# Start-up of the attention kernel: head 0's weight loads in per-tile pieces, a reordered A fold, and a smaller warm-up operand cleared by VectorE

A Trainium2 kernel in raw Bass, reviewed for correctness before it was run.

## The reference

~~~python
import numpy as np
import jax
import jax.numpy as jnp
def _softmax(x, axis=-1):
    return jax.nn.softmax(x, axis=axis)
def _gelu(x):
    return jax.nn.gelu(x, approximate=True)
def _silu(x):
    return jax.nn.silu(x)
def _sigmoid(x):
    return jax.nn.sigmoid(x)
def _layernorm(x, axis=-1, eps=1e-05):
    m = jnp.mean(x, axis=axis, keepdims=True)
    v = jnp.var(x, axis=axis, keepdims=True)
    return (x - m) / jnp.sqrt(v + eps)
def _scatter_add(tgt, idx, src, axis=0):
    return tgt.at[idx].add(src)
def _segment_sum(src, seg, n):
    return jax.ops.segment_sum(src, seg, n)
kernel_name = 'mk_xattn_seq_d1_seqx_r4_bcb896'
def setup_inputs(seed: int=0):
    np.random.seed(seed)
    _w = jnp.asarray
    def _rec_inputs():
        import jax
        import jax.numpy as jnp
        _rk = jax.random.key(seed)
        x = -0.0009896 + 1 * jax.random.normal(jax.random.fold_in(_rk, 1), (8, 256, 256), jnp.float32)
        _lenS = 256 - jax.random.randint(jax.random.fold_in(_rk, 7), (8,), 0, max(1, 256 // 4) + 1, jnp.int32)
        _lenS2 = 256 - jax.random.randint(jax.random.fold_in(_rk, 8), (8,), 0, max(1, 256 // 4) + 1, jnp.int32)
        _ctx_768P = jax.random.normal(jax.random.fold_in(_rk, 11), (8, 16, 192), jnp.float32)
        _ctx_768c = jax.random.dirichlet(jax.random.fold_in(_rk, 511), 0.3 * jnp.ones((16,), jnp.float32), (8, 256))
        _ctx_768t = jnp.einsum('bsk,bkd->bsd', _ctx_768c, _ctx_768P)
        _ctx_768t = _ctx_768t * jax.lax.rsqrt(jnp.mean(jnp.square(_ctx_768t)) + 1e-12) * 0.953939
        ctx_768 = 0.00095986 + 0.999812 * (_ctx_768t + 0.3 * jax.random.normal(jax.random.fold_in(_rk, 611), (8, 256, 192), jnp.float32))
        _validS = jnp.arange(256)[None, :] < _lenS[:, None]
        _validS2 = jnp.arange(256)[None, :] < _lenS2[:, None]
        _causal = jnp.tril(jnp.ones((256, 256), dtype=bool))
        mask_BxS2_if1 = jnp.where(jnp.ones((8, 256), dtype=bool), 1, 0).astype(jnp.int32)
        return (x, ctx_768, mask_BxS2_if1)
    x, ctx_768, mask_BxS2_if1 = _rec_inputs()
    def _L0_xattn_setup():
        import jax, jax.numpy as jnp
        import numpy as np
        import math
        H = 8
        D = 256
        D_I = 256
        D_L = 192
        EPS = 1e-05
        key = jax.random.key(seed)
        ks = jax.random.split(key, 8)
        B, NQ, NK = (8, 196, 128)
        img_embed = jax.random.normal(ks[0], (B, NQ, D_I), dtype=jnp.float32)
        sent_embed = jax.random.normal(ks[1], (B, NK, D_L), dtype=jnp.float32)
        atten_mask = jnp.ones((B, NK), dtype=jnp.int32)
        Wq = jax.random.normal(ks[2], (D_I, H * D), dtype=jnp.float32) * (1.0 / math.sqrt(D_I))
        Wk = jax.random.normal(ks[3], (D_L, H * D), dtype=jnp.float32) * (1.0 / math.sqrt(D_L))
        Wv = jax.random.normal(ks[4], (D_L, H * D), dtype=jnp.float32) * (1.0 / math.sqrt(D_L))
        Wo = jax.random.normal(ks[5], (H * D, D_I), dtype=jnp.float32) * (1.0 / math.sqrt(H * D))
        gamma = jnp.ones((D_I,), dtype=jnp.float32)
        beta = jnp.zeros((D_I,), dtype=jnp.float32)
        return {'img_embed': img_embed, 'sent_embed': sent_embed, 'atten_mask': atten_mask, 'Wq': Wq, 'Wk': Wk, 'Wv': Wv, 'Wo': Wo, 'gamma': gamma, 'beta': beta}
    _L0_xattn_all = _L0_xattn_setup()
    _L0_xattn_in = {k: v for k, v in _L0_xattn_all.items() if k in ('Wq', 'Wk', 'Wv', 'Wo', 'gamma', 'beta')}
    del _L0_xattn_all
    return {'x': x, 'ctx_768': ctx_768, 'mask_BxS2_if1': mask_BxS2_if1, 'L0_xattn_Wq': _L0_xattn_in['Wq'], 'L0_xattn_Wk': _L0_xattn_in['Wk'], 'L0_xattn_Wv': _L0_xattn_in['Wv'], 'L0_xattn_Wo': _L0_xattn_in['Wo'], 'L0_xattn_gamma': _L0_xattn_in['gamma'], 'L0_xattn_beta': _L0_xattn_in['beta']}
def reference(x, ctx_768, mask_BxS2_if1, L0_xattn_Wq, L0_xattn_Wk, L0_xattn_Wv, L0_xattn_Wo, L0_xattn_gamma, L0_xattn_beta):
    import jax
    import jax.numpy as jnp
    def _L0_xattn_ref(img_embed, sent_embed, atten_mask, Wq, Wk, Wv, Wo, gamma, beta):
        import jax, jax.numpy as jnp
        import numpy as np
        import math
        H = 8
        D = 256
        D_I = 256
        D_L = 192
        EPS = 1e-05
        B = img_embed.shape[0]
        Q = (img_embed @ Wq).reshape(B, -1, H, D).transpose(0, 2, 1, 3)
        K = (sent_embed @ Wk).reshape(B, -1, H, D).transpose(0, 2, 1, 3)
        V = (sent_embed @ Wv).reshape(B, -1, H, D).transpose(0, 2, 1, 3)
        score = jnp.einsum('bhqd,bhkd->bhqk', Q, K) / math.sqrt(D)
        mask = (atten_mask != 0)[:, None, None, :]
        score = jnp.where(mask, score, -jnp.inf)
        attn = jax.nn.softmax(score, axis=-1)
        ctx = jnp.einsum('bhqk,bhkd->bqhd', attn, V).reshape(B, -1, H * D)
        out = ctx @ Wo + img_embed
        mu = jnp.mean(out, axis=-1, keepdims=True)
        var = jnp.var(out, axis=-1, keepdims=True)
        return (out - mu) * jax.lax.rsqrt(var + EPS) * gamma + beta
    x = _L0_xattn_ref(x, ctx_768, mask_BxS2_if1, L0_xattn_Wq, L0_xattn_Wk, L0_xattn_Wv, L0_xattn_Wo, L0_xattn_gamma, L0_xattn_beta)
    return x
_drawn_inputs = setup_inputs
def setup_inputs(seed=0):
    import zlib
    import numpy as np
    out = dict(_drawn_inputs(seed))
    spreads = {'L0_xattn_gamma': (1.0, 0.2), 'L0_xattn_beta': (0.0, 0.1)}
    factors = {}
    for name, (base, spread) in spreads.items():
        noise = np.random.default_rng([zlib.crc32(name.encode()), seed]).standard_normal(out[name].shape)
        drawn = base * np.exp(spread * noise) if base else spread * noise
        out[name] = jnp.asarray(drawn.astype(out[name].dtype))
    for name, factor in factors.items():
        out[name] = (out[name] * factor).astype(out[name].dtype)
    return out
~~~

## The kernel before

This version passed the check below.

Parts that the change does not touch are left out, as marked.

~~~python
from contextlib import ExitStack
import numpy as np
import concourse.bass as bass
from concourse import mybir
F32 = mybir.dt.float32
F32R = mybir.dt.float32r
I32 = mybir.dt.int32
ALU = mybir.AluOpType
ACT = mybir.ActivationFunctionType
P = 128
B = 8
S = 256
KV = 256
H = 8
D = 256
DI = 256
DL = 192
EPS = 1e-5
SCALE = 1.0 / D ** 0.5
UP = DL - P
PAIRS = H // 2
STEPS = B * PAIRS
QT = S // P
KT = KV // P
IT = DI // P
DT = D // P
PW = 2 * P + 2 * UP
MASKED = -3.0e38
WARMING = 4
LAG = 3
OUT_LAG = LAG + 1
SQ = 32
SQUARES = KV // SQ
ROWS = P // SQ
APART = 16
def attention_kernel(nc, xT, x, ctxT, ctx, mask, wqT, wkT, wvT, wo, gamma, beta, out, scratch):
    es = ExitStack()
    with es:
        def sb(name, shape, dt=F32):
            return es.enter_context(nc.sbuf_tensor(name, shape, dt))
        def bank(name, shape):
            return es.enter_context(nc.psum_tensor(name, shape, F32))
        def sem(name):
            return es.enter_context(nc.semaphore(name))
        wq_raw = sb("wq_raw", [P, H * DT, DI])
        wk_raw = sb("wk_raw", [P, H * DT, DL])
        wv_raw = sb("wv_raw", [P, H * DT, DL])
        wo_raw = sb("wo_raw", [P, H * DT, DI])
        A_hi = sb("A_hi", [P, IT, PAIRS * PW], F32R)
        A_lo = sb("A_lo", [P, IT, PAIRS * PW], F32R)
        ctxL_hi = sb("ctxL_hi", [P, KT, P], F32R)
        ctxL_lo = sb("ctxL_lo", [P, KT, P], F32R)
        ctxU = sb("ctxU", [P, KT, 2 * UP], F32R)
        tL_hi = sb("tL_hi", [P, 2, S], F32R)
        tL_lo = sb("tL_lo", [P, 2, S], F32R)
        tU_hi = sb("tU_hi", [P, S], F32R)
        tU_lo = sb("tU_lo", [P, S], F32R)
        eps_col = sb("eps_col", [P, QT])
        power_col = sb("power_col", [P, QT])
        gL_hi = sb("gL_hi", [P, 2, S + APART], F32R)[:, :, 0:S]
        gL_lo = sb("gL_lo", [P, 2, S + APART], F32R)[:, :, 0:S]
        gU = sb("gU", [P, 2, S + APART], F32R)[:, :, 0:S]
        xT_hi = sb("xT_hi", [P, IT, S], F32R)
        xT_lo = sb("xT_lo", [P, IT, S], F32R)
        ctxT_hi = sb("ctxT_hi", [P, 2, KV], F32R)
        ctxT_lo = sb("ctxT_lo", [P, 2, KV], F32R)
        CL_hi = sb("CL_hi", [P, H, DI], F32R)
        CL_lo = sb("CL_lo", [P, H, DI], F32R)
        CU_hi = sb("CU_hi", [P, PAIRS, DI], F32R)
        CU_lo = sb("CU_lo", [P, PAIRS, DI], F32R)
        pT_hi = [sb(f"pT_hi{n}", [P, KT, 2, S], F32R) for n in range(2)]
        pT_lo = [sb(f"pT_lo{n}", [P, KT, 2, S], F32R) for n in range(2)]
        gamma_sb = sb("gamma_sb", [P, DI])
        beta_sb = sb("beta_sb", [P, DI])
        ident = sb("ident", [P, P])
        zeros = sb("zeros", [P, DI])
        xT_raw = sb("xT_raw", [P, IT, S])
        ctxT_raw = sb("ctxT_raw", [P, 2, KV])
        ctx_raw = sb("ctx_raw", [P, KT, DL])
        mask_raw = sb("mask_raw", [P, KV], I32)
        mask_low = sb("mask_low", [P, KV])
        mask_bias = sb("mask_bias", [P, KV])
        x_res = sb("x_res", [P, QT, DI])
        neg_scores = sb("neg_scores", [P, 2 * QT, KV])
        probs = [sb(f"probs{n}", [P, 2 * QT, KV]) for n in range(2)]
        squares = sb("squares", [P, SQUARES, 2 * QT, SQ])
        pT_raw = [sb(f"pT_raw{n}", [P, KT, ROWS, 2 * QT, SQ]) for n in range(2)]
        tU_moved = sb("tU_moved", [P, S])
        tU = sb("tU", [P, S])
        y = sb("y", [P, QT, DI])
        y_scaled = sb("y_scaled", [P, QT, DI])
        y_out = sb("y_out", [P, QT, DI])
        y_last = neg_scores[:, 0:QT, :]
        stats = sb("stats", [P, QT, 6])
        mean_var = sb("mean_var", [P, QT, 2])
        neg_max = sb("neg_max", [P, 2 * QT])
        row_sum = sb("row_sum", [P, 2 * QT])
        inv_sum = sb("inv_sum", [P, 2 * QT])
        var_eps = sb("var_eps", [P, QT])
        rstd = sb("rstd", [P, QT])
        score_bank = [bank("score_bank0", [P, QT, KV]), bank("score_bank1", [P, QT, KV])]
        tL_bank = bank("tL_bank", [P, 2, S])
        tU_bank = bank("tU_bank", [P, 2, S])
        gL_bank = bank("gL_bank", [P, 2, S])
        gU_bank = bank("gU_bank", [P, 2, S])
        out_bank = bank("out_bank", [P, QT, DI])
        spare_bank = bank("spare_bank", [P, 2, S])
        fold_banks = [spare_bank, out_bank, tL_bank, tU_bank]
# ... lines 109 to 112 left out
        def places(name, t):
            if not (isinstance(t, int) and t == STEPS - 2):
                return {"tL": (tL_bank, tL_hi[:], tL_lo[:]),
                        "tU": (tU_bank, tU_hi[:], tU_lo[:])}[name]
            return {"tL": (score_bank[0], xT_hi[:], xT_lo[:]),
                    "tU": (score_bank[1], gU[:, 0, :], gU[:, 1, :])}[name]
        def output(t, q):
            if q == 0 and isinstance(t, int) and t >= STEPS - PAIRS:
                return spare_bank[:].rearrange("p a c -> p (a c)")[:, 0:DI]
            return out_bank[:, q, :]
        q_head_in = [sem(f"q_head_in{h}") for h in range(2)]
# ... lines 124 to 177 left out
        def batch_of(src, b):
            if isinstance(b, int):
                return src[b]
            return src[bass.ds(b, 1)].rearrange("o p a c -> p (o a) c")
        @block.sync
        def _(sp):
            def load_xT(b):
                sp.dma_start(xT_raw[:], batch_of(xT, b)).then_inc(xT_in, 16)
            def load_ctxT(b):
                sp.dma_start(ctxT_raw[:], batch_of(ctxT, b)).then_inc(ctxT_in, 16)
            def load_ctx(b):
                sp.dma_start(ctx_raw[:], batch_of(ctx, b)).then_inc(ctx_in, 16)
            def load_x_res(b):
                sp.dma_start(x_res[:], batch_of(x, b)).then_inc(x_res_in, 16)
            def load_mask(b):
                src = mask[b:b + 1] if isinstance(b, int) else mask[bass.ds(b, 1)]
                sp.dma_start(mask_raw[:], src.broadcast_to((P, KV))).then_inc(mask_in, 16)
            def store_out(b):
                sp.wait_ge(y_out_done, QT * b + QT)
                sp.dma_start(batch_of(out, b), y_out[:]).then_inc(out_stored, 16)
            sp.sem_inc(out_stored, 16)
            for j in range(PAIRS):
                if j > 0:
                    tiles = slice(2 * j * DT, 2 * (j + 1) * DT)
                    sp.dma_start(wk_raw[:, tiles], wkT[:, tiles]).then_inc(q_weights_in[j], 16)
                    sp.dma_start(wq_raw[:, tiles], wqT[:, tiles]).then_inc(q_weights_in[j], 16)
                else:
                    for h in range(2):
                        tiles = slice(h * DT, (h + 1) * DT)
                        sp.dma_start(wk_raw[:, tiles], wkT[:, tiles]).then_inc(q_head_in[h], 16)
                    load_xT(0)
            load_ctxT(0)
            load_mask(0)
            load_ctx(0)
            for j in range(PAIRS):
                tiles = slice(2 * j * DT, 2 * (j + 1) * DT)
                sp.dma_start(wv_raw[:, tiles], wvT[:, tiles]).then_inc(o_weights_in[j], 16)
                sp.dma_start(wo_raw[:, tiles], wo[:, tiles]).then_inc(o_weights_in[j], 16)
            load_x_res(0)
            sp.dma_start(gamma_sb[:], gamma.broadcast_to((P, DI))).then_inc(affine_in, 16)
            sp.dma_start(beta_sb[:], beta.broadcast_to((P, DI))).then_inc(affine_in, 16)
            def load_ahead(b):
                sp.wait_ge(xT_split, b)
                load_xT(b)
                sp.wait_ge(ctxT_split, b)
                load_ctxT(b)
                sp.wait_ge(mask_lowered, b)
                load_mask(b)
            def load_ctx_ahead(b):
                sp.wait_ge(ctx_split, 2 * b)
                load_ctx(b)
            def load_residual(b):
                sp.wait_ge(out_bank_read, b + 1)
                load_x_res(b)
            def carry_squares(t, j, raw_free=True):
                sp.wait_ge(squares_done, 2 * t + 2)
                sp.dma_start(scratch[j].rearrange("i c k jj r -> (i c) (k jj r)"),
                             squares[:].rearrange("p s n r -> p (s n r)")).then_inc(squares_stored, 16)
                sp.wait_ge(squares_stored, 16 * t + 16)
                if raw_free:
                    sp.wait_ge(pT_split, 2 * (t - 2) + 2)
                for jj in range(ROWS):
                    sp.dma_start(pT_raw[j % 2][SQ * jj:SQ * (jj + 1)].rearrange("c k i n r -> c k i (n r)"),
                                 scratch[j][:, :, :, jj, :].rearrange("i c k r -> c k i r")).then_inc(pT_in[j % 2], 16)
            load_ahead(1)
# ... lines 243 to 247 left out
            carry_squares(4, 0)
            with sp.Fori(1, B - 1) as b:
                load_ahead(b + 1)
                carry_squares(PAIRS * b + 1, 1)
                carry_squares(PAIRS * b + 2, 2)
                carry_squares(PAIRS * b + 3, 3)
                load_ctx_ahead(b + 1)
                load_residual(b)
                carry_squares(PAIRS * b + 4, 0)
                store_out(b - 1)
            carry_squares(STEPS - 3, 1)
            load_residual(B - 1)
            store_out(B - 2)
            for q in range(QT):
                sp.wait_ge(y_out_done, QT * (B - 1) + 1 + q)
                sp.dma_start(out[B - 1][:, q, :], y_last[:, q, :]).then_inc(out_stored, 16)
            sp.wait_ge(out_stored, 16 * (B + QT))
        @block.tensor
        def _(pe):
            def split_products(into, pairs, first=True, last=True, shared=False):
                for n, (stationary, moving) in enumerate(pairs):
                    ins = nc.tensor.matmul(into, stationary, moving, start=first and n == 0,
                                           stop=last and n == len(pairs) - 1, skip_group_check=shared)
                return ins
            def fold_A(h):
                if h < 2:
                    pe.wait_ge(q_head_in[h], 32)
                elif h % 2 == 0:
                    pe.wait_ge(q_weights_in[h // 2], 32)
                if h >= len(fold_banks):
                    pe.wait_ge(A_split, 2 * (h - len(fold_banks)) + 2)
                dst = fold_banks[h % len(fold_banks)][:].rearrange("p a c -> p (a c)")
                for i in range(IT):
                    for d in range(DT):
                        ins = nc.tensor.matmul(dst[:, i * DL:(i + 1) * DL],
                                               wq_raw[:, h * DT + d, i * P:(i + 1) * P],
                                               wk_raw[:, h * DT + d, :], start=d == 0, stop=d == DT - 1)
                ins.then_inc(A_product, 1)
            def fold_C(j):
                pe.wait_ge(o_weights_in[j], 32)
                if j == 0:
                    pe.wait_ge(A_split, 2 * H)
                if j >= 2:
                    pe.wait_ge(C_split, 2 * (PAIRS - 1 - j) + 2)
                lower, upper = fold_C_banks(j)
                for hh in range(2):
                    h = 2 * j + hh
                    for d in range(DT):
                        ins = nc.tensor.matmul(lower[:, hh, :], wv_raw[:, h * DT + d, 0:P],
                                               wo_raw[:, h * DT + d, :], start=d == 0, stop=d == DT - 1)
                ins.then_inc(C_product, 1)
                for hh in range(2):
                    h = 2 * j + hh
                    for d in range(DT):
                        ins = nc.tensor.matmul(upper[hh * UP:(hh + 1) * UP, 0, :],
                                               wv_raw[:, h * DT + d, P:DL],
                                               wo_raw[:, h * DT + d, :], start=d == 0, stop=d == DT - 1)
                ins.then_inc(C_product, 1)
            def query_products(t, j, b):
                if j == 0:
                    pe.wait_ge(xT_split, b + 1)
                col = j * PW
                def tile(into, at):
                    pairs = []
                    for i in range(IT):
                        hi, lo = A_hi[:, i, at:at + P], A_lo[:, i, at:at + P]
                        pairs += [(hi, xT_hi[:, i, :]), (hi, xT_lo[:, i, :]), (lo, xT_hi[:, i, :])]
# ... lines 315 to 318 left out
            def scores(t, j, b, heads=(0, 1)):
                if j == 0:
                    pe.wait_ge(ctxT_split, b + 1)
                for hh in heads:
                    if hh == 0:
                        pe.wait_ge(g_hi_done, 3 * t + 3)
                        pe.wait_ge(g_split, 3 * t + 2)
                    for q in range(QT):
                        rows = slice(q * P, (q + 1) * P)
                        hi, lo, up = gL_hi[:, hh, rows], gL_lo[:, hh, rows], gU[:, hh, rows]
                        split_products(score_bank[hh][:, q, :],
                                       [(up, ctxT_hi[:, 1, :]), (up, ctxT_lo[:, 1, :]),
                                        (hi, ctxT_hi[:, 0, :]), (hi, ctxT_lo[:, 0, :])], last=False)
                        if hh == 0 and q == 0:
                            pe.wait_ge(g_split, 3 * t + 3)
                        ins = split_products(score_bank[hh][:, q, :], [(lo, ctxT_hi[:, 0, :])], first=False)
                    ins.then_inc(scores_done, 1)
            def transposes(t):
                for hh in range(2):
                    pe.wait_ge(probs_done, 2 * t + 1 + hh)
                    if t == STEPS - 1:
                        pe.wait_ge(pT_split, 2 * t - 1 + hh)
                    for k in range(KT):
                        for q in range(QT):
# ... lines 343 to 346 left out
            def context_products(t, j, b):
                if j == 0:
                    pe.wait_ge(C_split, 2 * (PAIRS - 1))
                    pe.wait_ge(ctx_split, 2 * b + 2)
                hi, lo, tL, tU = pT_hi[j % 2], pT_lo[j % 2], places("tL", t)[0], places("tU", t)[0]
                def halves(into, stationary, moving, first=False, last=False):
# ... lines 353 to 355 left out
                    return ins
                pe.wait_ge(pT_hi_done, 2 * t + 2)
                if isinstance(t, int) and t == STEPS - 1:
                    for k in range(KT):
                        halves(tU, ctxU[:, k, :], hi[:, k], first=k == 0)
                    pe.wait_ge(pT_split, 2 * t + 2)
                    for k in range(KT):
                        upper = halves(tU, ctxU[:, k, :], lo[:, k], last=k == KT - 1)
# ... lines 364 to 373 left out
                if isinstance(t, int) and STEPS - 4 <= t < STEPS - 2:
                    pe.wait_ge(tU_summed, 2 * t)
                for k in range(KT):
                    halves(tU, ctxU[:, k, :], hi[:, k], first=k == 0)
                by_squares = not (isinstance(t, int) and t >= STEPS - 2)
                for k in range(KT):
                    pe.wait_ge(pT_split, 2 * t + (k + 1 if by_squares else 2))
                    end = k == KT - 1
                    lower = halves(tL, ctxL_hi[:, k, :], lo[:, k], last=end)
# ... lines 383 to 386 left out
            def output_lower(t, j, b, q):
                _, L_hi, L_lo = places("tL", t)
                own = isinstance(t, int) and t >= STEPS - PAIRS
                if j == 0 and q == (1 if own else 0):
                    pe.wait_ge(out_bank_read, b + 1)
                if j == 0:
                    pe.wait_ge(C_split, 2 * PAIRS)
                pe.wait_ge(t_split, 2 * t + 1)
                rows = slice(q * P, (q + 1) * P)
                pairs = []
                for hh in range(2):
                    hi, lo, h = L_hi[:, hh, rows], L_lo[:, hh, rows], 2 * j + hh
                    pairs += [(hi, CL_hi[:, h]), (hi, CL_lo[:, h]), (lo, CL_hi[:, h])]
                split_products(output(t, q), pairs, first=j == 0 and (q == 0 or own), last=False, shared=True)
            def output_upper(t, j, q):
                _, U_hi, U_lo = places("tU", t)
                pe.wait_ge(t_split, 2 * t + 2)
                rows = slice(q * P, (q + 1) * P)
                hi, lo = U_hi[:, rows], U_lo[:, rows]
                pairs = [(hi, CU_hi[:, j]), (hi, CU_lo[:, j]), (lo, CU_hi[:, j])]
                return split_products(output(t, q), pairs, first=False, last=j == PAIRS - 1, shared=True)
            def output_lowers(t, j, b):
                for q in range(QT):
                    output_lower(t, j, b, q)
            def output_uppers(t, j):
                for q in range(QT):
                    ins = output_upper(t, j, q)
                ins.then_inc(out_product, 1)
            def output_products(t, j, b):
                output_lowers(t, j, b)
                output_uppers(t, j)
            def step(t, j, b, folds=()):
                jb, bb = (j - LAG) % PAIRS, b - 1 if j < LAG else b
                ja, ba = (j + 1) % PAIRS, b + 1 if j == PAIRS - 1 else b
                scores(t, j, b)
                query_products(t + 1, ja, ba)
                if not (isinstance(t, int) and t < OUT_LAG):
                    output_products(t - OUT_LAG, j, b - 1)
                for pair in folds:
                    fold_C(pair)
                if not (isinstance(t, int) and t < LAG):
                    context_products(t - LAG, jb, bb)
            pe.wait_ge(zeros_made, 1)
            for _ in range(WARMING):
                nc.tensor.matmul(score_bank[0][:, 0, :], zeros[:, 0:P], zeros[:], start=True, stop=True)
            for h in range(H - 2):
                fold_A(h)
            pe.wait_ge(A_split, 4)
            query_products(0, 0, 0)
            for h in range(H - 2, H):
                fold_A(h)
            for t in range(PAIRS):
                step(t, t, 0, folds=[t])
            for t in range(PAIRS, PAIRS + 2):
                step(t, t % PAIRS, t // PAIRS)
            with pe.Fori(1, B - 1) as b:
                step(PAIRS * b + 2, 2, b)
                step(PAIRS * b + 3, 3, b)
                step(PAIRS * b + 4, 0, b + 1)
                step(PAIRS * b + 5, 1, b + 1)
            step(STEPS - 2, 2, B - 1)
            scores(STEPS - 1, 3, B - 1)
            output_lowers(STEPS - 5, 3, B - 2)
            context_products(STEPS - 4, 0, B - 1)
            output_uppers(STEPS - 5, 3)
            pe.wait_ge(constants, 3)
            transposes(STEPS - 2)
            output_lowers(STEPS - 4, 0, B - 1)
# ... lines 455 to 466 left out
        def _(act):
            def hi_part(dst, src):
                return nc.scalar.activation(dst, src, ACT.Copy)
            def A_hi_part(h):
                act.wait_ge(A_product, h + 1)
                src = fold_banks[h % len(fold_banks)][:].rearrange("p a c -> p (a c)")[:, 0:IT * DL] \
                    .rearrange("p (i f) -> p i f", i=IT)
                low = (h // 2) * PW + (h % 2) * P
                up = (h // 2) * PW + 2 * P + (h % 2) * UP
                hi_part(A_hi[:, :, low:low + P], src[:, :, 0:P]).then_inc(A_hi_done, 1)
                hi_part(A_hi[:, :, up:up + UP], src[:, :, P:DL]).then_inc(A_hi_done, 1)
            def C_hi_part(j):
                lower, upper = fold_C_banks(j)
                act.wait_ge(C_product, 2 * j + 1)
                hi_part(CL_hi[:, 2 * j:2 * j + 2, :], lower[:]).then_inc(C_hi_done, 1)
                act.wait_ge(C_product, 2 * j + 2)
                hi_part(CU_hi[:, j, :], upper[:, 0, :]).then_inc(C_hi_done, 1)
            def ctxT_hi_part(b):
                act.wait_ge(ctxT_in, 16 * b + 16)
                hi_part(ctxT_hi[:], ctxT_raw[:]).then_inc(ctxT_hi_done, 1)
            def gU_hi_part(t):
                act.wait_ge(g_product, 2 * t + 1)
                hi_part(gU[0:UP, 0, :], gU_bank[0:UP, 0, :]).then_inc(g_hi_done, 1)
                hi_part(gU[UP:P, 1, :], gU_bank[UP:P, 0, :]).then_inc(g_hi_done, 1)
            def gL_hi_part(t):
                act.wait_ge(g_product, 2 * t + 2)
                hi_part(gL_hi[:], gL_bank[:]).then_inc(g_hi_done, 1)
            def exponentials(t, j, heads=(0, 1)):
                if not (isinstance(t, int) and t < 2):
                    act.wait_ge(squares_done, 2 * (t - 1))
                for n in [QT * hh + q for hh in heads for q in range(QT)]:
                    act.wait_ge(max_done, 4 * t + 1 + n)
                    nc.scalar.activation(probs[j % 2][:, n, :], neg_scores[:, n, :], ACT.Exp,
                                         bias=neg_max[:, n:n + 1], scale=-1.0,
                                         accum_out=row_sum[:, n:n + 1]).then_inc(exp_done, 1)
            def xT_hi_part(b):
                act.wait_ge(xT_in, 16 * b + 16)
                hi_part(xT_hi[:], xT_raw[:]).then_inc(xT_hi_done, 1)
            def pT_hi_part(t, j):
                if isinstance(t, int) and t >= STEPS - 2:
                    for hh in range(2):
                        act.wait_ge(pT_done, 2 * (t - STEPS + 2) + 1 + hh)
                        hi_part(pT_hi[j % 2][:, :, hh, :], pT_banks[hh][:]).then_inc(pT_hi_done, 1)
                    return
                act.wait_ge(pT_in[j % 2], 16 * ROWS // 2 * (t - j % 2) + 16 * ROWS)
                for k in range(KT):
                    hi_part(pT_hi[j % 2][:, k].rearrange("p hh (q i r) -> p (hh q) i r", q=QT, i=ROWS),
                            pT_raw[j % 2][:, k].rearrange("p i n r -> p n i r")).then_inc(pT_hi_done, 1)
            def ctx_hi_part(b):
                act.wait_ge(ctx_in, 16 * b + 16)
                lower, upper = ctx_raw[:, :, 0:P], ctx_raw[:, :, P:DL]
                hi_part(ctxL_hi[:], lower).then_inc(ctx_hi_done, 1)
                hi_part(ctxU[:, :, 0:UP], upper).then_inc(ctx_hi_done, 1)
            def tL_hi_part(t, nth=1):
                act.wait_ge(t_product, 2 * t + nth)
                L_bank, L_hi, _ = places("tL", t)
                hi_part(L_hi, L_bank[:]).then_inc(t_hi_done, 1)
            def tU_move(t, nth=2):
                act.wait_ge(t_product, 2 * t + nth)
                U_bank = places("tU", t)[0]
                nc.scalar.activation(tU_moved[0:UP, :], U_bank[UP:P, 0, :], ACT.Copy).then_inc(tU_share_moved, 1)
# ... lines 528 to 531 left out
            def tU_hi_part(t):
                act.wait_ge(tU_summed, 2 * t + 2)
                if isinstance(t, int) and STEPS - 4 <= t < STEPS - 2:
                    act.wait_ge(out_product, t)
                hi_part(places("tU", t)[1], tU[:]).then_inc(t_hi_done, 1)
            def step(t, j, b, folds=()):
                before = not (isinstance(t, int) and t < OUT_LAG)
                if before:
                    t_hi_part(t - OUT_LAG)
                if j == PAIRS - 1 and not (isinstance(t, int) and t < PAIRS):
                    ctx_hi_part(b)
                exponentials(t, j, heads=[0])
                if before:
                    tU_hi_part(t - OUT_LAG)
                exponentials(t, j, heads=[1])
                if j == PAIRS - 1:
                    ctxT_hi_part(b + 1)
                gU_hi_part(t + 1)
                gL_hi_part(t + 1)
                if j == 2 and not (isinstance(b, int) and b == B - 1):
                    xT_hi_part(b + 1)
                if isinstance(t, int) and t == 1:
                    ctx_hi_part(b)
                if not (isinstance(t, int) and t < LAG - 1):
                    pT_hi_part(t - LAG + 1, (j - LAG + 1) % PAIRS)
                for pair in folds:
                    C_hi_part(pair)
            for h in range(2):
                tiles = slice(h * DT, (h + 1) * DT)
                act.dma_start(wq_raw[:, tiles], wqT[:, tiles]).then_inc(q_head_in[h], 16)
            A_hi_part(0)
            A_hi_part(1)
            xT_hi_part(0)
            for h in range(2, H - 2):
                A_hi_part(h)
            gU_hi_part(0)
            gL_hi_part(0)
            ctxT_hi_part(0)
            for h in range(H - 2, H):
                A_hi_part(h)
            for t in range(PAIRS):
                step(t, t, 0, folds=[t])
            for t in range(PAIRS, PAIRS + 2):
                step(t, t % PAIRS, t // PAIRS)
            with act.Fori(1, B - 1) as b:
                step(PAIRS * b + 2, 2, b)
                step(PAIRS * b + 3, 3, b)
                step(PAIRS * b + 4, 0, b + 1)
                step(PAIRS * b + 5, 1, b + 1)
            step(STEPS - 2, 2, B - 1)
            t_hi_part(STEPS - 5)
# ... lines 583 to 597 left out
            tU_hi_part(STEPS - 1)
        @block.vector
        def _(dve):
            def waited():
                dve.sem_inc(waits_passed, 1)
            def lo_part(dst, whole, hi):
                return nc.vector.tensor_tensor(dst, whole, hi.bitcast(F32), ALU.subtract)
            def A_lo_part(h):
                src = fold_banks[h % len(fold_banks)][:].rearrange("p a c -> p (a c)")[:, 0:IT * DL] \
                    .rearrange("p (i f) -> p i f", i=IT)
                low = (h // 2) * PW + (h % 2) * P
                up = (h // 2) * PW + 2 * P + (h % 2) * UP
# ... lines 610 to 622 left out
            def finish_mask(b):
                dve.wait_ge(mask_lowered, b + 1)
                nc.vector.tensor_scalar(mask_bias[:], mask_low[:], 4.0, None, ALU.mult).then_inc(mask_ready, 1)
            def gU_lo_part(t, hh):
                dve.wait_ge(g_hi_done, 3 * t + 1 + hh)
# ... lines 628 to 678 left out
            def add_residual(b):
                dve.wait_ge(x_res_in, 16 * b + 16)
                dve.wait_ge(out_product, PAIRS * b + PAIRS)
                nc.vector.tensor_tensor(y[:], out_bank[:], x_res[:], ALU.add).then_inc(out_bank_read, 1)
            def statistics(b):
                dve.wait_ge(out_bank_read, b + 2)
                for q in range(QT):
                    nc.vector.bn_stats(stats[:, q, :], y[:, q, :]).then_inc(stats_done, 1)
                for q in range(QT):
                    dve.wait_ge(stats_done, QT * b + q + 1)
                    waited()
                    nc.vector.bn_aggr(mean_var[:, q, :], stats[:, q, :]).then_inc(mean_done, 1)
            def centre_tile(q):
                nc.vector.scalar_tensor_tensor(
                    y_scaled[:, q, :], y[:, q, :], mean_var[:, q, 0:1], gamma_sb[:],
                    ALU.subtract, ALU.mult).then_inc(y_scaled_done, 1)
            def normalise_tile(b, q, into):
                dve.wait_ge(y_scaled_done, QT * b + q + 1)
                nc.vector.scalar_tensor_tensor(
                    into[:, q, :], y_scaled[:, q, :], rstd[:, q:q + 1], beta_sb[:],
                    ALU.mult, ALU.add).then_inc(y_out_done, 1)
# ... lines 700 to 721 left out
                if j == 2 and not (isinstance(b, int) and b == B - 1):
                    lower_mask(b + 1)
                inverse_sum(t, 1)
                if j == 3:
                    finish_mask(b + 1)
                if by_squares:
                    transpose_squares(t, j, 0)
                if ends is not None and j == 0:
                    centre(ends)
                gU_lo_part(t + 1, 0)
                gU_lo_part(t + 1, 1)
                gL_lo_part(t + 1)
                if by_squares:
                    transpose_squares(t, j, 1)
                if ends is not None and j == 0:
                    normalise(ends)
                if ends is not None and j == 3:
                    add_residual(ends)
                    statistics(ends)
                for pair in folds:
                    C_lo_part(pair)
            dve.sem_inc(out_bank_read, 1)
            for h in range(H - 2):
                A_lo_part(h)
            gU_lo_part(0, 0)
            gU_lo_part(0, 1)
            gL_lo_part(0)
            for h in range(H - 2, H):
                A_lo_part(h)
            lower_mask(0)
            finish_mask(0)
            for t in range(PAIRS):
                step(t, t, 0, folds=[t])
            dve.wait_ge(affine_in, 32)
            for t in range(PAIRS, PAIRS + 2):
                step(t, t % PAIRS, t // PAIRS)
            with dve.Fori(1, B - 1) as b:
                step(PAIRS * b + 2, 2, b)
                step(PAIRS * b + 3, 3, b, ends=b - 1)
                step(PAIRS * b + 4, 0, b + 1, ends=b - 1)
                step(PAIRS * b + 5, 1, b + 1)
            step(STEPS - 2, 2, B - 1)
            t_lo_part_lower(STEPS - 5)
# ... lines 765 to 784 left out
            tU_sum(STEPS - 1)
            t_lo_part_lower(STEPS - 1)
            t_lo_part_upper(STEPS - 1)
            normalise(B - 2)
            for q in range(QT):
                dve.wait_ge(out_product, STEPS + q)
                if q == 0:
                    dve.wait_ge(x_res_in, 16 * B)
                nc.vector.tensor_tensor(y[:, q, :], output(STEPS - 1, q), x_res[:, q, :], ALU.add) \
                    .then_inc(out_bank_read, 1)
                dve.wait_ge(out_bank_read, B + 1 + q)
                nc.vector.bn_stats(stats[:, q, :], y[:, q, :]).then_inc(stats_done, 1)
                dve.wait_ge(stats_done, QT * (B - 1) + 1 + q)
                nc.vector.bn_aggr(mean_var[:, q, :], stats[:, q, :]).then_inc(mean_done, 1)
                dve.wait_ge(mean_done, QT * (B - 1) + 1 + q)
                centre_tile(q)
            for q in range(QT):
                dve.wait_ge(rstd_done, B + q)
                normalise_tile(B - 1, q, y_last)
        @block.gpsimd
        def _(pool):
            nc.gpsimd.memset(zeros[:], 0.0).then_inc(zeros_made, 1)
            nc.gpsimd.memset(ident[:], 0.0).then_inc(constants, 1)
            nc.gpsimd.memset(eps_col[:], EPS)
            nc.gpsimd.memset(power_col[:], -0.5).then_inc(constants, 1)
            pool.wait_ge(constants, 2)
            nc.gpsimd.affine_select(out=ident[:], in_=ident[:], compare_op=ALU.not_equal, fill=1.0, base=0,
                                    pattern=[[-1, P]], channel_multiplier=1).then_inc(constants, 1)
            def normalise_probs(t, j, heads=(0, 1)):
                for hh in heads:
                    rows = slice(QT * hh, QT * hh + QT)
                    inv = inv_sum[:, rows].rearrange("p (n o) -> p n o", o=1).broadcast_to((P, QT, KV))
                    pool.wait_ge(inv_done, 2 * t + 1 + hh)
                    nc.gpsimd.tensor_tensor(probs[j % 2][:, rows, :], probs[j % 2][:, rows, :], inv, ALU.mult) \
                        .then_inc(probs_done, 1)
            def deviation(b):
                pool.wait_ge(mean_done, QT * b + QT)
                nc.gpsimd.tensor_tensor(var_eps[:], mean_var[:, :, 1], eps_col[:], ALU.add).then_inc(var_eps_done, 1)
                pool.wait_ge(var_eps_done, b + 1)
                nc.gpsimd.tensor_tensor(rstd[:], var_eps[:], power_col[:], ALU.pow).then_inc(rstd_done, 1)
            def lo_part(dst, whole, hi):
                return nc.gpsimd.tensor_tensor(dst, whole, hi.bitcast(F32), ALU.subtract)
            def xT_lo_part(b):
                pool.wait_ge(xT_hi_done, b + 1)
                lo_part(xT_lo[:], xT_raw[:], xT_hi[:]).then_inc(xT_split, 1)
            def pT_lo_part(t, j):
                for k in range(KT):
                    pool.wait_ge(pT_hi_done, 2 * t + 1 + k)
                    nc.gpsimd.tensor_tensor(
                        pT_lo[j % 2][:, k].rearrange("p hh (q i r) -> p (hh q) i r", q=QT, i=ROWS),
                        pT_raw[j % 2][:, k].rearrange("p i n r -> p n i r"),
# ... lines 836 to 882 left out
def kernel(x, ctx_768, mask_BxS2_if1, L0_xattn_Wq, L0_xattn_Wk, L0_xattn_Wv, L0_xattn_Wo, L0_xattn_gamma,
           L0_xattn_beta):
    import concourse.bacc as bacc
    from concourse.bass_utils import run_bass_kernel_spmd
    def tiles(a):
        *lead, rows, cols = a.shape
        return np.ascontiguousarray(np.moveaxis(a.reshape(*lead, rows // P, P, cols), -3, -2))
# ... lines 890 to 907 left out
    args = [nc.dram_tensor(name, a.shape, mybir.dt.from_np(a.dtype), kind="ExternalInput").ap()
            for name, a in inputs.items()]
    out = nc.dram_tensor("out", (B, P, QT, DI), F32, kind="ExternalOutput").ap()
    scratch = nc.dram_tensor("scratch", (PAIRS, ROWS, SQ, KT, ROWS, 2 * QT * SQ), F32, kind="Internal").ap()
# ... lines 912 to 916 left out
~~~

## The change

The change aims to start real TensorE work sooner. Head 0's `wk` and `wq` slices are loaded one contraction tile at a time from the SP and ACT queues, and `fold_A(0)` starts on tile `d=0` while tile `d=1` is still arriving. To allow that, the fold runs `d` outermost and keeps both output column blocks of one PSUM bank open, with a single clearing `start`. The warm-up matmuls become seven of 128 columns on a smaller `zeros` tile, which VectorE now clears because it is idle at that point.

~~~diff
--- before.py
+++ after.py
@@ -25,9 +25,9 @@
 IT = DI // P
 DT = D // P
 PW = 2 * P + 2 * UP
 MASKED = -3.0e38
-WARMING = 4
+WARMING = 7
 LAG = 3
 OUT_LAG = LAG + 1
 SQ = 32
 SQUARES = KV // SQ
@@ -72,9 +72,9 @@
         pT_lo = [sb(f"pT_lo{n}", [P, KT, 2, S], F32R) for n in range(2)]
         gamma_sb = sb("gamma_sb", [P, DI])
         beta_sb = sb("beta_sb", [P, DI])
         ident = sb("ident", [P, P])
-        zeros = sb("zeros", [P, DI])
+        zeros = sb("zeros", [P, P])
         xT_raw = sb("xT_raw", [P, IT, S])
         ctxT_raw = sb("ctxT_raw", [P, 2, KV])
         ctx_raw = sb("ctx_raw", [P, KT, DL])
         mask_raw = sb("mask_raw", [P, KV], I32)
@@ -195,17 +195,16 @@
             def store_out(b):
                 sp.wait_ge(y_out_done, QT * b + QT)
                 sp.dma_start(batch_of(out, b), y_out[:]).then_inc(out_stored, 16)
             sp.sem_inc(out_stored, 16)
-            for j in range(PAIRS):
-                if j > 0:
-                    tiles = slice(2 * j * DT, 2 * (j + 1) * DT)
-                    sp.dma_start(wk_raw[:, tiles], wkT[:, tiles]).then_inc(q_weights_in[j], 16)
-                    sp.dma_start(wq_raw[:, tiles], wqT[:, tiles]).then_inc(q_weights_in[j], 16)
-                else:
-                    for h in range(2):
-                        tiles = slice(h * DT, (h + 1) * DT)
-                        sp.dma_start(wk_raw[:, tiles], wkT[:, tiles]).then_inc(q_head_in[h], 16)
+            for d in range(DT):
+                sp.dma_start(wk_raw[:, d:d + 1], wkT[:, d:d + 1]).then_inc(q_head_in[0], 16)
+            sp.dma_start(wk_raw[:, DT:2 * DT], wkT[:, DT:2 * DT]).then_inc(q_head_in[1], 16)
+            for j in range(1, PAIRS):
+                tiles = slice(2 * j * DT, 2 * (j + 1) * DT)
+                sp.dma_start(wk_raw[:, tiles], wkT[:, tiles]).then_inc(q_weights_in[j], 16)
+                sp.dma_start(wq_raw[:, tiles], wqT[:, tiles]).then_inc(q_weights_in[j], 16)
+                if j == 1:
                     load_xT(0)
             load_ctxT(0)
             load_mask(0)
             load_ctx(0)
@@ -269,20 +268,23 @@
                     ins = nc.tensor.matmul(into, stationary, moving, start=first and n == 0,
                                            stop=last and n == len(pairs) - 1, skip_group_check=shared)
                 return ins
             def fold_A(h):
-                if h < 2:
-                    pe.wait_ge(q_head_in[h], 32)
-                elif h % 2 == 0:
+                if h == 1:
+                    pe.wait_ge(q_head_in[1], 32)
+                elif h > 0 and h % 2 == 0:
                     pe.wait_ge(q_weights_in[h // 2], 32)
                 if h >= len(fold_banks):
                     pe.wait_ge(A_split, 2 * (h - len(fold_banks)) + 2)
                 dst = fold_banks[h % len(fold_banks)][:].rearrange("p a c -> p (a c)")
-                for i in range(IT):
-                    for d in range(DT):
+                for d in range(DT):
+                    if h == 0:
+                        pe.wait_ge(q_head_in[0], 32 * d + 32)
+                    for i in range(IT):
                         ins = nc.tensor.matmul(dst[:, i * DL:(i + 1) * DL],
                                                wq_raw[:, h * DT + d, i * P:(i + 1) * P],
-                                               wk_raw[:, h * DT + d, :], start=d == 0, stop=d == DT - 1)
+                                               wk_raw[:, h * DT + d, :], start=d == 0 and i == 0, stop=d == DT - 1,
+                                               skip_group_check=True)
                 ins.then_inc(A_product, 1)
             def fold_C(j):
                 pe.wait_ge(o_weights_in[j], 32)
                 if j == 0:
@@ -427,9 +429,9 @@
                 if not (isinstance(t, int) and t < LAG):
                     context_products(t - LAG, jb, bb)
             pe.wait_ge(zeros_made, 1)
             for _ in range(WARMING):
-                nc.tensor.matmul(score_bank[0][:, 0, :], zeros[:, 0:P], zeros[:], start=True, stop=True)
+                nc.tensor.matmul(score_bank[0][:, 0, 0:P], zeros[:], zeros[:], start=True, stop=True)
             for h in range(H - 2):
                 fold_A(h)
             pe.wait_ge(A_split, 4)
             query_products(0, 0, 0)
@@ -555,11 +557,11 @@
                 if not (isinstance(t, int) and t < LAG - 1):
                     pT_hi_part(t - LAG + 1, (j - LAG + 1) % PAIRS)
                 for pair in folds:
                     C_hi_part(pair)
-            for h in range(2):
-                tiles = slice(h * DT, (h + 1) * DT)
-                act.dma_start(wq_raw[:, tiles], wqT[:, tiles]).then_inc(q_head_in[h], 16)
+            for d in range(DT):
+                act.dma_start(wq_raw[:, d:d + 1], wqT[:, d:d + 1]).then_inc(q_head_in[0], 16)
+            act.dma_start(wq_raw[:, DT:2 * DT], wqT[:, DT:2 * DT]).then_inc(q_head_in[1], 16)
             A_hi_part(0)
             A_hi_part(1)
             xT_hi_part(0)
             for h in range(2, H - 2):
@@ -739,8 +741,9 @@
                     add_residual(ends)
                     statistics(ends)
                 for pair in folds:
                     C_lo_part(pair)
+            nc.vector.memset(zeros[:], 0.0).then_inc(zeros_made, 1)
             dve.sem_inc(out_bank_read, 1)
             for h in range(H - 2):
                 A_lo_part(h)
             gU_lo_part(0, 0)
@@ -802,9 +805,8 @@
                 dve.wait_ge(rstd_done, B + q)
                 normalise_tile(B - 1, q, y_last)
         @block.gpsimd
         def _(pool):
-            nc.gpsimd.memset(zeros[:], 0.0).then_inc(zeros_made, 1)
             nc.gpsimd.memset(ident[:], 0.0).then_inc(constants, 1)
             nc.gpsimd.memset(eps_col[:], EPS)
             nc.gpsimd.memset(power_col[:], -0.5).then_inc(constants, 1)
             pool.wait_ge(constants, 2)
~~~

## The check

The check is the build for the chip, then a run in the instruction-level simulator with its race detector on. The run must end, and the outputs must be finite and agree with the reference within bounds. The ways it can end:

A. it passes
B. a data race: two accesses to the same memory (SBUF, PSUM or DRAM) that nothing orders, a PSUM bank conflict among them
C. a semaphore race: a wait that different increments can meet, or an increment or clear that is not ordered with a wait and can change what the wait sees
D. deadlock or hang: instructions wait on each other for ever, whether the build finds the cycle, the simulator stops, or the run times out
E. NaN or inf turns up in an output or on the way
F. wrong values: finite, but they differ from the reference by more than the check allows
G. a read of memory that was never written or still holds another tile's data, or an access out of bounds
H. the build refuses the kernel: no space, an operand or instruction that the hardware rules do not allow, or a check of the builder such as low-precision accumulation
I. the chip stops the program with an error

## The review, before the run

**Weight semaphore of head 0 (highest risk).** `q_head_in[0]` now collects four DMA completions of 16.
- SP issues `wk_raw[:, 0:1]` and `wk_raw[:, 1:2]`.
- ACT issues `wq_raw[:, 0:1]` and `wq_raw[:, 1:2]`.

All four are issued with no wait between them, so all can be in flight together. PE runs `pe.wait_ge(q_head_in[0], 32 * d + 32)`, which is 32 before `d=0` and 64 before `d=1`.

The value 64 needs all four DMAs and is sound. The value 32 is half of the total, and several pairs reach it:
- `wk` d0 + `wq` d0, the pair intended;
- `wk` d0 + `wk` d1, if SP runs ahead of ACT;
- `wq` d0 + `wq` d1, if ACT runs ahead;
- partial engine counts from three or four DMAs.

In the second case the `d=0` matmul reads `wq_raw[:, 0, ...]` before it has landed. Issue order on each queue does not help, because nothing orders SP against ACT. The Trainium skill's DMA page also says completion is not FIFO per issuing engine and asks for one semaphore per in-flight slot.

The old code waited for 32 on a semaphore that received exactly 32. `q_weights_in[j]` and the new `q_head_in[1]` (one SP DMA, one ACT DMA, wait 32) still do. Even if the simulated timing lands both d0 pieces first, the d1 increments are unordered with the wait for 32. A detector of semaphore races should object to that. A separate semaphore for each `d` would close it.

**PSUM groups in `fold_A`.** Both blocks, columns 0–191 and 192–383, lie in one 512-column bank.
- `start=d == 0 and i == 0` clears the bank's bits for all 128 partitions.
- `i=1, d=0` finds clear bits and overwrites; `d=1` accumulates on both blocks.
- A `start` on `i=1` would not have damaged completed data, but with `d` outermost it would have cleared block 0's bits. Leaving it out is right.
- `skip_group_check=True` with a single clear is the idiom `output_lower` already uses on `out_bank`.
- The last instruction is still `d=1, i=1`, so `A_product` rises once per head, after both blocks. Bank reuse still waits on `A_split`.

**Warm-up.** `zeros` is [128,128]. Stationary and moving are both `zeros[:]`, and the output `score_bank[0][:, 0, 0:P]` has 128 columns, so shapes agree. No other engine uses that bank yet, and `scores` later restarts it on PE. No visible code still needs 256 columns of `zeros`.

**`zeros_made`.** The GpSimd increment is removed and one is added on `nc.vector.memset(zeros[:], 0.0)`. The count stays 1 and PE waits for 1. The memset is DVE's first instruction and waits for nothing. The `constants` count is still 3: ident, power_col, select.

**Load order.** `load_xT(0)` moves behind pair 1's weights but waits for nothing. `xT_hi_part(0)` still waits for 16, so there is no cycle. Pairs 1 to 3 still load every tile, head 1 loads tiles 2–3, and head 0 loads tiles 0 and 1, so no weight tile is missed.

**Waits in `fold_A`.** `h == 1` waits for `q_head_in[1]`; even `h > 0` waits for its pair; odd `h` from 3 is covered by the preceding even head. Head 0 waits inside the `d` loop.

**Shapes and numerics.** `wk_raw[:, d:d + 1]` and `wkT[:, d:d + 1]` are both [128,1,192]. The sum over `d` keeps its order for each output, so values match whenever the loads have landed.

The least trusted place is the wait for 32 on `q_head_in[0]`. The same fault could be reported as a data race on `wq_raw` or `wk_raw`, or as a read of unwritten memory.

Chances: A 0.12, B 0.10, C 0.70, D 0.01, E 0.01, F 0.01, G 0.02, H 0.02, I 0.01.

Forecast: C.

## The result

The version failed with a semaphore race.

~~~text
SemaphoreRace: PE (I-284) waits for semaphore $100 q_head_in0 >= 32, which can be met by Activation (I-1529) (incremented it to 16), SP (I-53) (incremented it to 32) and also by Activation (I-1530) (incremented it to 48), SP (I-54) (incremented it to 64): on hardware the wait may pass after either.
~~~

## The repair

A later version passed the same check. Against the failing version:

~~~diff
--- before.py
+++ after.py
@@ -114,19 +114,19 @@
             if not (isinstance(t, int) and t == STEPS - 2):
                 return {"tL": (tL_bank, tL_hi[:], tL_lo[:]),
                         "tU": (tU_bank, tU_hi[:], tU_lo[:])}[name]
             return {"tL": (score_bank[0], xT_hi[:], xT_lo[:]),
                     "tU": (score_bank[1], gU[:, 0, :], gU[:, 1, :])}[name]
         def output(t, q):
             if q == 0 and isinstance(t, int) and t >= STEPS - PAIRS:
                 return spare_bank[:].rearrange("p a c -> p (a c)")[:, 0:DI]
             return out_bank[:, q, :]
-        q_head_in = [sem(f"q_head_in{h}") for h in range(2)]
+        q_head_in = [sem(f"q_head_in{n}") for n in range(DT + 1)]
         q_weights_in = {j: sem(f"q_weights_in{j}") for j in range(1, PAIRS)}
         o_weights_in = [sem(f"o_weights_in{j}") for j in range(PAIRS)]
         affine_in = sem("affine_in")
         xT_in = sem("xT_in")
         ctxT_in = sem("ctxT_in")
         ctx_in = sem("ctx_in")
         mask_in = sem("mask_in")
         x_res_in = sem("x_res_in")
         out_stored = sem("out_stored")
@@ -191,20 +191,20 @@
                 sp.dma_start(x_res[:], batch_of(x, b)).then_inc(x_res_in, 16)
             def load_mask(b):
                 src = mask[b:b + 1] if isinstance(b, int) else mask[bass.ds(b, 1)]
                 sp.dma_start(mask_raw[:], src.broadcast_to((P, KV))).then_inc(mask_in, 16)
             def store_out(b):
                 sp.wait_ge(y_out_done, QT * b + QT)
                 sp.dma_start(batch_of(out, b), y_out[:]).then_inc(out_stored, 16)
             sp.sem_inc(out_stored, 16)
             for d in range(DT):
-                sp.dma_start(wk_raw[:, d:d + 1], wkT[:, d:d + 1]).then_inc(q_head_in[0], 16)
-            sp.dma_start(wk_raw[:, DT:2 * DT], wkT[:, DT:2 * DT]).then_inc(q_head_in[1], 16)
+                sp.dma_start(wk_raw[:, d:d + 1], wkT[:, d:d + 1]).then_inc(q_head_in[d], 16)
+            sp.dma_start(wk_raw[:, DT:2 * DT], wkT[:, DT:2 * DT]).then_inc(q_head_in[DT], 16)
             for j in range(1, PAIRS):
                 tiles = slice(2 * j * DT, 2 * (j + 1) * DT)
                 sp.dma_start(wk_raw[:, tiles], wkT[:, tiles]).then_inc(q_weights_in[j], 16)
                 sp.dma_start(wq_raw[:, tiles], wqT[:, tiles]).then_inc(q_weights_in[j], 16)
                 if j == 1:
                     load_xT(0)
             load_ctxT(0)
             load_mask(0)
             load_ctx(0)
@@ -264,27 +264,27 @@
         @block.tensor
         def _(pe):
             def split_products(into, pairs, first=True, last=True, shared=False):
                 for n, (stationary, moving) in enumerate(pairs):
                     ins = nc.tensor.matmul(into, stationary, moving, start=first and n == 0,
                                            stop=last and n == len(pairs) - 1, skip_group_check=shared)
                 return ins
             def fold_A(h):
                 if h == 1:
-                    pe.wait_ge(q_head_in[1], 32)
+                    pe.wait_ge(q_head_in[DT], 32)
                 elif h > 0 and h % 2 == 0:
                     pe.wait_ge(q_weights_in[h // 2], 32)
                 if h >= len(fold_banks):
                     pe.wait_ge(A_split, 2 * (h - len(fold_banks)) + 2)
                 dst = fold_banks[h % len(fold_banks)][:].rearrange("p a c -> p (a c)")
                 for d in range(DT):
                     if h == 0:
-                        pe.wait_ge(q_head_in[0], 32 * d + 32)
+                        pe.wait_ge(q_head_in[d], 32)
                     for i in range(IT):
                         ins = nc.tensor.matmul(dst[:, i * DL:(i + 1) * DL],
                                                wq_raw[:, h * DT + d, i * P:(i + 1) * P],
                                                wk_raw[:, h * DT + d, :], start=d == 0 and i == 0, stop=d == DT - 1,
                                                skip_group_check=True)
                 ins.then_inc(A_product, 1)
             def fold_C(j):
                 pe.wait_ge(o_weights_in[j], 32)
                 if j == 0:
@@ -553,20 +553,20 @@
                 if j == 2 and not (isinstance(b, int) and b == B - 1):
                     xT_hi_part(b + 1)
                 if isinstance(t, int) and t == 1:
                     ctx_hi_part(b)
                 if not (isinstance(t, int) and t < LAG - 1):
                     pT_hi_part(t - LAG + 1, (j - LAG + 1) % PAIRS)
                 for pair in folds:
                     C_hi_part(pair)
             for d in range(DT):
-                act.dma_start(wq_raw[:, d:d + 1], wqT[:, d:d + 1]).then_inc(q_head_in[0], 16)
-            act.dma_start(wq_raw[:, DT:2 * DT], wqT[:, DT:2 * DT]).then_inc(q_head_in[1], 16)
+                act.dma_start(wq_raw[:, d:d + 1], wqT[:, d:d + 1]).then_inc(q_head_in[d], 16)
+            act.dma_start(wq_raw[:, DT:2 * DT], wqT[:, DT:2 * DT]).then_inc(q_head_in[DT], 16)
             A_hi_part(0)
             A_hi_part(1)
             xT_hi_part(0)
             for h in range(2, H - 2):
                 A_hi_part(h)
             gU_hi_part(0)
             gL_hi_part(0)
             ctxT_hi_part(0)
             for h in range(H - 2, H):
~~~

## Which parts matter

Each of these was run through the same check:

- only the part of the repair at lines 200 to 201 (from `sp.dma_start(wk_raw[:, d:d + 1], wkT[:, d:d + 1]).then_inc(q_head_in[0`) of the failing version: was refused by the build ("IndexError: list index out of range /   line 914, in kernel: attention_kernel(nc, *args, out, scratch) /   line 182, in attention_kernel: @block.sync")
- only the part of the repair at lines 273 to 273 (from `pe.wait_ge(q_head_in[1], 32)`) of the failing version: was refused by the build ("IndexError: list index out of range /   line 914, in kernel: attention_kernel(nc, *args, out, scratch) /   line 264, in attention_kernel: @block.tensor")
- only the part of the repair at lines 562 to 563 (from `act.dma_start(wq_raw[:, d:d + 1], wqT[:, d:d + 1]).then_inc(q_head_in[`) of the failing version: was refused by the build ("IndexError: list index out of range /   line 914, in kernel: attention_kernel(nc, *args, out, scratch) /   line 468, in attention_kernel: @block.scalar")
- the repair without its part at lines 123 to 123 (from `q_head_in = [sem(f"q_head_in{h}") for h in range(2)]`) of the failing version: was refused by the build ("IndexError: list index out of range /   line 914, in kernel: attention_kernel(nc, *args, out, scratch) /   line 182, in attention_kernel: @block.sync")
- the repair without its part at lines 273 to 273 (from `pe.wait_ge(q_head_in[1], 32)`) of the failing version: failed with a data race ("RaceCondition: Single-core race (core 0) / READ(wk_raw) without proper synchronization with prior op WRITE(wk_raw) that updates q_head_in2 to 32, but this READ only waited on q_head_in2 >= 0. The prior op is SDMA packets on HWDGE queue of SP (qSPDynamicHW) engines 0,1,2,3,4,5,6,7,8,9,10,11,12,13,14,15 (#2 on engine 0). / Prior Instruction I-55 :  SP DMACopy out=[dt.float32@wk_raw_set+384:[[3072, 128], [1, 384]]] in=[dt.float32@in_wkT_set+384:[[3072, 128], [1, 384]]] queue=qSPDynamicHW mode=Copy oob_is_err=True cce_op=AluOpType.bypass single_packet=False ")
- the repair without its part at lines 281 to 281 (from `pe.wait_ge(q_head_in[0], 32 * d + 32)`) of the failing version: deadlocked ("DeadlockException: Deadlock detected! / simulate(): machine quiescent with 76 timeline(s) still parked — deadlock: /   core 0 I-1533: parked on SemWait { wait: SyncWait { sync_type: semaphore, id: 119, ant_name: Some("A_product"), wait_mode: sem_ge_imm, wait_value: Some(1), wait_reg: None }, receive_overhead_ns: 8 }")

## Why

**The fault.** In the failing version four DMAs raise one semaphore. SP issues `sp.dma_start(wk_raw[:, d:d + 1], wkT[:, d:d + 1]).then_inc(q_head_in[0], 16)` for `d` = 0 and 1. ACT issues the matching `wq_raw` pair, also on `q_head_in[0]`. With `DT` = 2 the total is 4 × 16 = 64.

PE waits `pe.wait_ge(q_head_in[0], 32 * d + 32)`: 32 before the `d=0` matmuls, 64 before the `d=1` matmuls. The wait for 64 needs all four DMAs. The wait for 32 needs any 32 of the 64 counts.

No wait separates the four DMAs, and SP and ACT issue independently. The message reports what follows from that. In the order it lists, ACT I-1529 brings the count to 16 and SP I-53 to 32, then ACT I-1530 to 48 and SP I-54 to 64. The first two read as the `d=0` pair, each being the lower number of its engine. The objection is that the later two increments could meet the wait for 32 just as well.

The old code did not have this. Each `q_head_in[h]` received one `wk` DMA and one `wq` DMA, 32 in all, and the wait was for 32.

**The repair.** It makes `DT + 1` = 3 semaphores:
- `q_head_in[0]` and `q_head_in[1]` each take one `wk` tile and one `wq` tile of head 0;
- `q_head_in[DT]` takes head 1's two DMAs.

Every one receives exactly 32 and every wait is for 32, so no wait can be met without both of its DMAs complete. This cures the ordering: a count of 32 can no longer come from another tile's load. PE still begins on tile 0 while tile 1 may be in flight.

**What the runs of parts decide.** The hunks depend on each other.
- The SP, ACT or `fold_A(1)` hunk alone indexes `q_head_in[DT]` = `q_head_in[2]` in a list of two, and the build stops with `IndexError`. So does the repair without the longer list.
- Without the change at line 273, `fold_A(1)` waits on `q_head_in[1]`, which now counts head 0's tile 1. Nothing on PE waits for `q_head_in2`, and the tool reports a data race on `wk_raw` at offset 384 = 2 × 192, where head 1's first tile starts.
- Without the change at line 281, `fold_A(0)` at `d=1` still waits for 64 on `q_head_in[0]`, which now receives only 32. In PE's code that wait stands before `ins.then_inc(A_product, 1)`. `A_product` therefore stays at 0, and the reported instruction is parked on `A_product` ≥ 1. That wait fits ACT's `A_hi_part(0)`, though the message does not name the engine.

No run leaves out only the SP or only the ACT hunk.

**What has nothing to do with it.** The repair leaves untouched the `d`-outermost fold with its single `start`, `skip_group_check=True`, the seven smaller warm-up matmuls, the VectorE memset of `zeros`, and the moved `load_xT(0)`. The repaired version passed with all of them.

**Not settled.** The failing run does not show whether any matmul in the simulator actually read a tile before it landed. The listed order suggests the intended pair came first there. Nor does it show whether a data race would have been reported after the semaphore race.

## On a chip

Yes, harm is possible: the `d=0` matmuls could pass the wait while `wk_raw` or `wq_raw` tile 0 is still stale, which would corrupt head 0's A product. This rests on the Trainium skill's DMA page, which says completion is not FIFO per issuing engine and reports stale reads on trn2 when two DMAs in flight share a semaphore. This kernel was not run on a chip.

## The review in hindsight

The review forecast C, and that is the result. The deciding step was the count: four DMAs of 16 on `q_head_in[0]` against a wait for 32, "half of the total". It followed this by listing which pairs could supply those 32 counts. It compared this with the old code, `q_weights_in[j]` and the new `q_head_in[1]`, where the wait equals the full total, and so isolated the one wait that changed kind.

It also said the detector should object even if the simulated timing lands the intended pieces first. That agrees with the order printed in the message. Its proposed cure, a separate semaphore for each `d`, is what the repair does.

The areas it closed as safe (the PSUM group with one `start`, the warm-up shapes, `zeros_made`, the load order) all remain in the version that passed. The evidence shows no real flaw in the review.

## What to carry to other kernels

When one load is cut into pieces so that work can start on the first, recount every semaphore: a wait below the total of the DMA increments that may be in flight with no wait between them does not say which pieces have landed. Give each piece its own semaphore, with the wait equal to its full total, because issue order on a DMA queue or across two issuing engines is no completion order. When semaphores are then renumbered, change list, producers and waits together: here one stale wait gave a data race and another a deadlock.
